# A change to a kernel

A Trainium2 kernel in raw Bass. Each change is traced through the code before it is run; then its result is given, and at the end why.

## The inputs

The reference program's inputs, by name, type and shape:

~~~text
x: float32 [32, 128, 128]
cond_256: float32 [32, 32]
cond_64: float32 [32, 64]
L0_cond_input_basis: float32 [32, 128]
L0_cond_mode_to_rank: float32 [32, 64]
L0_cond_output_basis: float32 [64, 128]
L0_attn_W_q: float32 [128, 128]
L0_attn_W_k: float32 [128, 128]
L0_attn_W_v: float32 [128, 128]
L0_attn_W_o: float32 [128, 128]
L0_attn_gn_weight: float32 [128]
L0_attn_gn_bias: float32 [128]
L0_cond2_rms_w: float32 [128]
L0_cond2_wg_W: float32 [128, 8]
L0_cond2_wg_b: float32 [8]
L0_cond2_gg_W: float32 [32, 8]
L0_cond2_gg_b: float32 [8]
L0_cond2_W1: float32 [8, 128, 256]
L0_cond2_b1: float32 [8, 256]
L0_cond2_W2: float32 [8, 256, 256]
L0_cond2_b2: float32 [8, 256]
L0_cond2_W3: float32 [8, 256, 128]
L0_cond2_b3: float32 [8, 128]
L0_ffn_w_gate: float32 [8, 128]
L0_ffn_W1: float32 [8, 128, 512]
L0_ffn_b1: float32 [8, 512]
L0_ffn_W2: float32 [8, 512, 128]
L0_ffn_b2: float32 [8, 128]
L1_cond_Wqkv: float32 [384, 128]
L1_cond_bqkv: float32 [384]
L1_cond_Wout: float32 [128, 128]
L1_cond_bout: float32 [128]
L1_cond_Wc1: float32 [128, 160]
L1_cond_bc1: float32 [128]
L1_cond_Wc2: float32 [16, 128]
L1_cond_bc2: float32 [16]
L1_cond_We1: float32 [128, 32]
L1_cond_be1: float32 [128]
L1_cond_We2: float32 [128, 128]
L1_cond_be2: float32 [128]
L1_cond_ln_g: float32 [128]
L1_cond_ln_b: float32 [128]
L1_attn_Wq: float32 [128, 1024]
L1_attn_Wk: float32 [128, 1024]
L1_attn_Wv: float32 [128, 1024]
L1_attn_Wb: float32 [128, 8]
L1_attn_Wa: float32 [128, 8]
L1_attn_A_log: float32 [8]
L1_attn_dt_bias: float32 [8]
L1_attn_Wg: float32 [128, 1024]
L1_attn_o_norm_w: float32 [128]
L1_attn_Wo: float32 [1024, 128]
L1_attn_W_fc: float32 [128, 512]
L1_attn_W_proj: float32 [512, 128]
L1_cond2_q_right: float32 [4, 32]
L1_cond2_spectral_gate: float32 [1, 1, 1, 32]
L1_ffn_W_in: float32 [128, 512]
L1_ffn_b_in: float32 [512]
L1_ffn_W_out: float32 [512, 128]
L1_ffn_b_out: float32 [128]
~~~

## The kernel

This version passes the check below. Parts that the changes do not touch are left out, as marked.

~~~python
from contextlib import ExitStack
import concourse.bass as bass
import numpy as np
from concourse import mybir
B = 32
T = 128
D = 128
GB = 4
GROUPS = B // GB
GT = GB * T
NE = 8
HALVES = 2
# ... lines 13 to 19 left out
AX = mybir.AxisListType
class Chain:
    def __init__(self, eng, sem):
        self.eng, self.sem, self.base, self.n = eng, sem, 0, 0
    def turn(self, it, per_turn, before=0):
        self.base, self.n = it * per_turn + before, 0
    def link(self, ins):
        ins.then_inc(self.sem, 1)
        self.n += 1
        self.eng.wait_ge(self.sem, self.base + self.n)
class Memory:
# ... lines 31 to 36 left out
    def sb(self, name, shape, dt=F32):
        return self.ctx.enter_context(self.nc.sbuf_tensor(f"{self.stage}_{name}", shape, dt))
    def ps(self, name, shape, dt=F32):
        return self.ctx.enter_context(self.nc.psum_tensor(f"{self.stage}_{name}", shape, dt))
# ... lines 41 to 56 left out
        last = nc.vector.max(g["t8"][:, b, :], g["p"][:, b, :])
# ... lines 58 to 61 left out
        last = nc.vector.match_replace(g["rest"][:, b, :], g["t8"][:, b, :], g["p"][:, b, :], 0.0)
# ... lines 63 to 65 left out
    rows = groups * GB
    g = {"rows": rows, "lg": m.sb("gate_logits", [128, rows, NE]), "p": m.sb("gate_weights", [128, rows, 2 * NE]),
         "mx": m.sb("gate_max", [128, rows]), "t8": m.sb("gate_top", [128, rows, 8]),
         "carry": m.sb("gate_carry", [128, 1]),
         "rest": m.sb("gate_rest", [128, rows, 2 * NE]), "cw": c["cw"]}
# ... lines 71 to 73 left out
def mixing_basis(nc, w, c, start_loads):
    K, R = 32, 64
# ... lines 76 to 86 left out
        prod = m.sb("prod", [K, R])
# ... lines 88 to 96 left out
        gram, folded, picked, spread, moved, products, sums, gate_rows, gate_bias, roots, chain, done = (
            m.sem(s) for s in ("gram", "folded", "picked", "spread", "moved", "products", "sums",
                               "gate_rows", "gate_bias", "roots", "chain", "done"))
# ... lines 100 to 116 left out
                nc.tensor.matmul(gb_ps[:], w["ones"][0:K, :], gg[:].rearrange("p b e -> p (b e)"), start=True, stop=False)
                nc.tensor.matmul(gb_ps[:], w["ones"][0:1, :], brow[:].rearrange("p b e -> p (b e)"),
                                 start=False, stop=True).then_inc(gate_bias, 1)
                with pe.Fori(0, R // 2 + 1) as turn:
                    pe.wait_ge(picked, turn + 1)
                    nc.tensor.matmul(row_ps[:].rearrange("p c r -> p (c r)"), w["ones"][0:R, 0:R + K],
                                     diag[:].rearrange("p c r -> p (c r)"), start=True, stop=True).then_inc(spread, 1)
                pe.wait_ge(products, 1)
                nc.tensor.matmul(sum_ps[:], w["ones"][0:K, 0:K], prod[:], start=True, stop=True).then_inc(sums, 1)
# ... lines 126 to 134 left out
                ch.link(nc.vector.scalar_tensor_tensor(a[0:R, :], w["ident"][0:R, 0:R], 1e-4, gram_ps[:], ALU.mult, ALU.add))
# ... lines 136 to 144 left out
                    nc.vector.tensor_tensor(diag[:], w["ident"][0:R, 0:R].unsqueeze(1).to_broadcast([R, 2, R]),
                                            a[0:R, bass.ds(turn * 2, 2)].unsqueeze(2).to_broadcast([R, 2, R]), ALU.mult).then_inc(picked, 1)
# ... lines 147 to 163 left out
                nc.vector.tensor_tensor(diag[:, 0, :], w["ident"][0:R, 0:R], cols[0:R, :], ALU.mult).then_inc(picked, 1)
# ... lines 165 to 173 left out
def retention(nc, w, c, dram):
    NH, HQ = 16, 4
    K, R = 32, 64
# ... lines 177 to 193 left out
        scale = m.sb("scale", [128, GB])
# ... lines 195 to 197 left out
        sq = m.sb("sq", [128, GT])
# ... lines 199 to 283 left out
                def values(u, half, b):
                    pe.wait_ge(v_kept, u + 1)
                    pe.wait_ge(p_made, (u * GB + b) * HD + 2 * HD)
                    pe.wait_ge(p3_made, u * GB + b + 1)
                    for k in range(HQ):
                        for i in range(HQ):
                            last = nc.tensor.matmul(y_ps[half][i * 32:(i + 1) * 32, b * T:(b + 1) * T],
                                                    vm[:, half, b, k * D + i * 32:k * D + (i + 1) * 32], pT[:, b % 2, i * HQ + k, :],
                                                    start=(k == 0), stop=(k == HQ - 1))
                    if b == GB - 1:
                        last.then_inc(y_made, 1)
# ... lines 295 to 308 left out
                        last = nc.tensor.matmul(tb[:, GB * NE + b:GB * NE + b + 1], sq[:, b * T:(b + 1) * T], w["ones"][:, 0:1],
                                                start=True, stop=True)
# ... lines 311 to 441 left out
                def residual(u, h, store, load):
                    dve.wait_ge(o_made, u + 1)
                    dve.wait_ge(res_in[h], load)
                    dve.wait_ge(x1_stored[h], store)
                    nc.vector.tensor_tensor(x1T[:, h, :], tb[:], xres[:, h, :], ALU.add).then_inc(x1_kept, 1)
# ... lines 447 to 511 left out
        upto = m.sb("upto", [128, NE, B])
# ... lines 513 to 515 left out
        tiles = m.sb("tiles", [128, NE])
# ... lines 517 to 528 left out
        rows = m.sb("rows", [128, 2, GB, D])
# ... lines 530 to 532 left out
        kept_made, counted, marked, added, mapped, turned, rows_kept, chain = (
            m.sem(s) for s in ("kept_made", "counted", "marked", "added", "mapped", "turned", "rows_kept", "chain"))
# ... lines 535 to 550 left out
                def turn(g):
                    pe.wait_ge(x_in[g], 16)
                    if g >= 2:
                        pe.wait_ge(rows_kept, g - 1)
                    for b in range(GB):
                        last = nc.tensor.transpose(turn_ps[g % 2][:, b, :], c["x1T"][:, g, b * T:(b + 1) * T], w["ident"][:])
                    last.then_inc(turned, 1)
                pe.wait_ge(kept_made, 1)
                by_pair = kept[:].rearrange("p e b -> p (e b)")
                nc.tensor.matmul(count_ps[:, 0, :], w["ones"][:], by_pair, start=True, stop=True)
                nc.tensor.matmul(count_ps[:, 1, :], w["below"][:], by_pair, start=True, stop=True).then_inc(counted, 1)
# ... lines 562 to 594 left out
                ch.link(nc.vector.tensor_tensor_scan(ends[:], w["ones"][:, 0:NE], tiles[:], 0.0, ALU.mult, ALU.add))
# ... lines 596 to 616 left out
                nc.vector.tensor_copy(c["place"][:], bounded[:])
# ... lines 618 to 661 left out
        turned, x_kept, staged, h1_made, h1_kept, h2_made, h2_kept, y_made, y_kept = (
            m.sem(s) for s in ("turned", "x_kept", "staged", "h1_made", "h1_kept", "h2_made", "h2_kept", "y_made", "y_kept"))
# ... lines 664 to 682 left out
                def turn(t):
                    pe.wait_ge(gathered[t % XR], 32 * (t // XR + 1))
                    if t >= 2:
                        pe.wait_ge(x_kept, t - 1)
                    for j in range(2):
                        last = nc.tensor.transpose(xT_ps[t % 2][:, j * 128:(j + 1) * 128], xg[:, t % XR, j * D:(j + 1) * D], w["ident"][:])
                    last.then_inc(turned, 1)
# ... lines 690 to 771 left out
        rows = m.sb("rows", [128, B, D])
# ... lines 773 to 777 left out
        mixed, turned, m_kept, stored, primed, chain = (m.sem(s) for s in ("mixed", "turned", "m_kept", "stored", "primed", "chain"))
# ... lines 779 to 791 left out
                def turn(u):
                    pe.wait_ge(mixed, (u + 1) * GB)
                    if u >= 2:
                        pe.wait_ge(m_kept, u - 1)
                    for b in range(GB):
                        last = nc.tensor.transpose(turn_ps[u % 2][:, b * T:(b + 1) * T], rows[:, u * GB + b, :], w["ident"][:])
                    last.then_inc(turned, 1)
# ... lines 799 to 846 left out
        turned, x_kept, staged, h_made, h_kept, y_made, y_kept = (
            m.sem(s) for s in ("turned", "x_kept", "staged", "h_made", "h_kept", "y_made", "y_kept"))
# ... lines 849 to 866 left out
                def turn(t):
                    pe.wait_ge(gathered[t % XR], 32 * (t // XR + 1))
                    if t >= 2:
                        pe.wait_ge(x_kept, t - 1)
                    for j in range(2):
                        last = nc.tensor.transpose(xT_ps[t % 2][:, j * 128:(j + 1) * 128], xg[:, t % XR, j * D:(j + 1) * D], w["ident"][:])
                    last.then_inc(turned, 1)
# ... lines 874 to 935 left out
        rows = m.sb("rows", [128, B, D])
# ... lines 937 to 941 left out
        mixed, turned, x_kept, padded, primed, chain = (m.sem(s) for s in ("mixed", "turned", "x_kept", "padded", "primed", "chain"))
# ... lines 943 to 964 left out
                        last = nc.tensor.transpose(turn_ps[u % 2][:, b * T:(b + 1) * T], rows[:, u * GB + b, :], w["ident"][:])
# ... lines 966 to 969 left out
                def residual(u):
                    dve.wait_ge(turned, u + 1)
                    if u >= 2:
                        dve.wait_ge(stored[u % 2], 16 * (u // 2))
                    nc.vector.tensor_tensor(x2T[:, u % 2, :], turn_ps[u % 2][:], c["x1T"][:, u, :], ALU.add).then_inc(x_kept, 1)
# ... lines 975 to 1004 left out
        first, r_kept, fp_made, var, root, normed, turned, turn_kept, logits, peak, exps, fa, nothing, stored, chain = (
            m.sem(s) for s in ("first", "r_kept", "fp_made", "var", "root", "normed", "turned", "turn_kept",
                               "logits", "peak", "exps", "fa", "nothing", "stored", "chain"))
# ... lines 1008 to 1022 left out
                nc.tensor.matmul(fp_ps[:], w["ones"][0:1, 0:B], w["be2"][:], start=False, stop=True).then_inc(fp_made, 1)
                pe.wait_ge(normed, 1)
                nc.tensor.transpose(fpT_ps[:], fp[:], w["ident"][0:B, 0:B]).then_inc(turned, 1)
# ... lines 1026 to 1061 left out
def field_attention(nc, w, c, dram):
    NH, HQ, GH = 16, 4, 8
    SCALE = HEAD_DIM ** -0.5
    EPS = 1e-6
    with ExitStack() as ctx:
# ... lines 1067 to 1085 left out
        sq = m.sb("sq", [128, GT])
        rt = m.sb("rt", [128, GT])
# ... lines 1088 to 1093 left out
        al = m.sb("al", [128, GROUPS, GB, GH])
# ... lines 1095 to 1109 left out
        with nc.Block() as block:
# ... lines 1111 to 1223 left out
                        last = nc.tensor.transpose(pt_ps[:, k, :], p[:, r, i * HQ + k, :], w["ident"][:])
# ... lines 1225 to 1297 left out
            def _(act):
# ... lines 1299 to 1313 left out
                def exp_scores(n, r, i):
                    act.wait_ge(s["peak"], n * HQ + i + 1)
                    for k in range(HQ):
                        h = i * HQ + k
                        last = nc.scalar.activation(p[:, r, h, :], s_ps[i][:, k, :], ACT.Exp, bias=nm[:, r, h:h + 1],
                                                    accum_out=zs[:, r, h:h + 1])
# ... lines 1320 to 1370 left out
            def _(dve):
# ... lines 1372 to 1445 left out
                before = ch.n
# ... lines 1447 to 1489 left out
def delta_rule(nc, w, dram):
    H, HH = 8, 4
    BL, NB = 32, 4
# ... lines 1493 to 1501 stand in the diff
        hv = m.sb("hv", [128, 2, T])
        aT = m.sb("aT", [128, 2, T])
        xo = m.sb("xo", [128, 2, T])
        al = m.sb("al", [128, 2, H * T])
        ball = m.sb("ball", [128, GROUPS + 1, GB * H])
# ... lines 1507 to 1512 stand in the diff
        qe = m.sb("qe", [128, RING, H])
        qn = m.sb("qn", [128, H])
        kn = m.sb("kn", [128, RING, H])
        ck = m.sb("ck", [128, H])
        dc = m.sb("dc", [128, 2, H, T])
        la = m.sb("la", [128, RING, H, 2 * T])
        ll = m.sb("ll", [128, BL, BL])
        dd = m.sb("dd", [128, BL, BL])
        prod = m.sb("prod", [128, BL * BL])
        di = m.sb("di", [128, 2, GB * H, T])
# ... lines 1523 to 1533 stand in the diff
        n_ps = m.ps("np", [128, GT])
        w_ps = m.ps("wp", [128, HH, T])
        k_rows, k_cols, q_cols = n_ps[:, 0:2 * T], n_ps[:, 256:256 + H], n_ps[:, 256 + H:256 + 2 * H]
# ... lines 1537 to 1545 stand in the diff
                self.n, self.two, self.four = t * RING + k, t * (RING // 2) + k // 2, t * (RING // GB) + k // GB
                self.half, self.pair, self.b, self.slot = k % 2, k // GB % 2, k % GB, k % RING
                self.group = bass.ds(self.four + 1, 1)
                self.group_v = bass.ds((t + 1) * (RING // GB) + (k // GB - 1), 1)
        def turns(eng, step, begin=lambda t: None):
            with eng.Fori(0, ROW_TURNS - 1) as t:
                begin(t)
                for k in range(RING):
                    step(t, k)
            begin(ROW_TURNS - 1)
            for k in range(RING):
                step(ROW_TURNS - 1, k)
        def looped(t):
            return not isinstance(t, int)
        heads = [slice(i * HH, (i + 1) * HH) for i in range(2)]
        with nc.Block() as block:
            @block.sync
            def _(sp):
# ... lines 1564 to 1591 left out
                def step(t, k):
# ... lines 1593 to 1638 left out
            def _(pe):
                def project(ps, p, heads):
                    for j, h in enumerate(heads):
# ... lines 1642 to 1651 stand in the diff
                        if p.n * 4 + i > 1:
                            pe.wait_ge(s["pre_kept"], p.n * 4 + i - 1)
                        project(z_ps[i % 2][:].rearrange("p (h a) t -> p h (a t)", a=2), p, range(2 * i, 2 * i + 2)).then_inc(s["pre_made"], 1)
                def norms(p, before=True):
                    pe.wait_ge(s["sq_kept"], p.n + 1)
# ... lines 1657 to 1663 left out
                def norm_columns(p):
                    pe.wait_ge(s["nrow_kept"], p.n + 1)
                    nc.tensor.matmul(k_cols, nrow[:, 0:T], w["headpick"][:], start=True, stop=True)
                    nc.tensor.matmul(q_cols, nrow[:, T:], w["headpick"][:], start=True, stop=True).then_inc(s["ncol_made"], 1)
# ... lines 1668 to 1675 left out
                def project_gate(r, i):
                    pe.wait_ge(s["v_kept"], r.n * 2 + i + 1)
                    nc.tensor.matmul(z_ps[i][:].rearrange("p h t -> p (h t)"), hv[:, r.half, :], w["dWg"][:, i * GT:(i + 1) * GT],
                                     start=True, stop=True).then_inc(s["g_made"], 1)
                def project_v(r, i):
                    if i == 0:
                        pe.wait_ge(hv_in[r.half], r.two * 16 + 16)
# ... lines 1683 to 1708 stand in the diff
                    last.then_inc(s["ot_made"], 1)
                def output(r):
                    pe.wait_ge(s["ot_kept"], r.n * 2 + 4)
                    for h in range(H):
                        last = nc.tensor.matmul(w_ps[:, 0, :], w["dWo"][:, h, :], oT[:, h, :], start=(h == 0), stop=(h == H - 1))
                    last.then_inc(s["wo_made"], 1)
                def step(t, k):
                    r, q, p, before = Row(t, k), Row(t, k + AHEAD), Row(t, k + AHEAD + 1), Row(t, k - 1)
                    if r.b == 0:
                        pe.wait_ge(inv_in[r.pair], (t + 1) * 16 * NB)
                    for i in range(2):
                        if looped(t) or k == 0:
                            pe.wait_ge(s["sq_kept"], r.n + AHEAD + 1)
# ... lines 1722 to 1765 stand in the diff
                            key_products(p, i)
# ... lines 1767 to 1772 stand in the diff
                    turn_output(last, i)
                output(last)
            @block.scalar
            def _(act):
                def square(p):
                    nc.scalar.activation(sq[:], kq[:, p.half, :, :], ACT.Square).then_inc(s["sq_kept"], 1)
# ... lines 1779 to 1785 left out
                def keep_kq(p, i):
                    act.wait_ge(s["kq_made"], (p.n - AHEAD - 1) * 2 + i + 1)
                    nc.scalar.activation(kq[:, p.half, heads[i], :], x_ps[i][:], ACT.Silu).then_inc(s["kq_kept"], 1)
                def keep_v(r):
                    for i in range(2):
                        act.wait_ge(s["v_made"], r.n * 2 + i + 1)
                        nc.scalar.activation(sv[:, heads[i], :], z_ps[i][:], ACT.Silu).then_inc(s["v_kept"], 1)
# ... lines 1793 to 1800 stand in the diff
                    keep_v(r)
# ... lines 1802 to 1863 stand in the diff
                def keep_rows(p):
                    ch.link(nc.vector.tensor_scalar(bt[:], ball[:].rearrange("p g h -> p (g h)")[:, bass.ds(p.n * H, H)], 0.0, None, ALU.add))
                    dve.wait_ge(s["n_made"], p.n + 1)
                    nc.vector.tensor_copy(nrow[:], k_rows).then_inc(s["nrow_kept"], 1)
                def keep_columns(p, squares, eps_q):
                    dve.wait_ge(s["ncol_made"], p.n + 1)
                    ch.link(nc.vector.tensor_scalar(squares, k_cols, EPS, None, ALU.add))
                    nc.vector.tensor_scalar(eps_q, q_cols, EPS, EPS * T, ALU.add, ALU.mult)
# ... lines 1872 to 1975 stand in the diff
    HT = 4
# ... lines 1977 to 1980 left out
    with ExitStack() as ctx:
# ... lines 1982 to 1985 left out
        sq = m.sb("sq", [128, GT])
# ... lines 1987 to 1997 left out
        qn = m.sb("qn", [128, 2])
# ... lines 1999 to 2010 left out
        carry = m.sb("carry", [128, 2])
# ... lines 2012 to 2044 left out
        with nc.Block() as block:
            @block.sync
            def _(sp):
                def load(g):
                    slot = bass.ds(g.n + 1, 1)
# ... lines 2050 to 2072 left out
            def _(pe):
# ... lines 2074 to 2081 left out
                def project(g):
                    pe.wait_ge(s["f2_low"], g.n + 2)
                    pe.wait_ge(s["f2_high"], g.n + 2)
                    pe.wait_ge(s["y_kept"], g.n + 1)
                    for j in range(HT):
                        last = nc.tensor.matmul(y_ps[:], w["Wproj"][:, j, :], f2[:, g.half, j, :], start=(j == 0), stop=(j == HT - 1))
                    last.then_inc(s["y_made"], 1)
# ... lines 2089 to 2177 left out
            def _(dve):
# ... lines 2179 to 2221 left out
                def residual(g):
                    dve.wait_ge(s["x3b_kept"], g.n + 1)
                    dve.wait_ge(s["y_made"], g.n + 1)
                    nc.vector.tensor_tensor(x3[:, g.half, :], y_ps[:], r2[:, g.half, :], ALU.mult).then_inc(s["y_kept"], 1)
                    dve.wait_ge(s["y_kept"], g.n + 2)
                    dve.wait_ge(s["xs_made"], g.n + 1)
                    nc.vector.tensor_tensor(x3[:, g.half, :], x3[:, g.half, :], xs[:, g.half, :], ALU.add).then_inc(s["x3_kept"], 1)
# ... lines 2229 to 2233 left out
                def scale(k):
# ... lines 2235 to 2274 left out
SHARED = {"ident": (128, 128), "ones": (128, 128), "mean": (128, 128)}
HEADS = {"headmask": (128, 16), "quartermask": (128, 4, 128), "condT": (32, 32)}
MIXING = {"raw": (32, 64), "OBT": (128, 64), "WqkvT": (128, 384), "wg1": (128, 8), "rms_w": (128, 1), "wgb": (1, 8),
# ... lines 2278 to 2281 left out
ROUTED = {"cw": ((128, NE, B), F32), "token": ((128, COLUMNS), U32), "place": ((128, 2, B), U32),
          "weight": ((128, 2, B), F32), "owner": ((1, TILES), I32)}
FIELDS = {"Wc1cT": (32, 128), "Wc1xT": (128, 128), "We1T": (32, 128), "We2T": (128, 128), "be2": (1, 128), "be1": (128, 1),
          "bc1": (128, 1), "lng": (32, 128), "lnb": (32, 128), "peT": (128, 128), "Alog": (128, 8), "WqT1": (128, 128),
# ... lines 2286 to 2292 stand in the diff
BASIS = ("raw", "OBT", "WqkvT", "ones", "wg1", "rms_w", "wgb", "ggb", "condT", "ggW", "ident")
KEPT = {"wg1": (128, 8), "obw": (64, 384), "gball": (128, GB + B, 8), "mtr": (32, 64), "c1b": (128, 2 * GB + B), "expA": (128, 8), "bqs": (128, 1)}
INPUTS = {"xT": (GROUPS + 2, 128, GT), **SHARED, **HEADS, **MIXING, **EXPERTS, **FIELDS, **DELTA, **LAST}
def program(nc, I, outT):
# ... lines 2297 to 2304 left out
    def place(ctx, names):
        for name, shape in names.items():
            w[name] = ctx.enter_context(nc.sbuf_tensor(f"w_{name}", shape, F32))
    first = {**MIXING, **SHARED, **HEADS}
# ... lines 2309 to 2355 left out
def laid_out(i):
    f = np.float32
    turned = lambda z: np.ascontiguousarray(z.T)
    column = lambda z: z[:, None]
    tiles = lambda z, n: z.reshape(n, 128, -1).transpose(1, 0, 2)
    rows = lambda z, n=128: np.broadcast_to(z[None], (n, z.shape[0]))
    behind = lambda z: np.concatenate([z, np.zeros((z.shape[0], GB), f)], 1)
    eye = np.eye(128, dtype=f)
# ... lines 2364 to 2400 left out
    a["bq"], a["bk"], a["bvb"] = column(bqkv[:D]), column(bqkv[D:2 * D]), rows(bqkv[2 * D:])
    a["bc2b"], a["bout"] = rows(i["L1_cond_bc2"]), column(i["L1_cond_bout"])
    a["eps6"], a["Alog"], a["dtb"] = np.full((128, 1), 1e-6, f), rows(i["L1_attn_A_log"]), rows(i["L1_attn_dt_bias"])
# ... lines 2404 to 2410 stand in the diff
    a["headpick"] = ((quarter == heads % 4) & (place == heads // 4)).astype(f)
    a["Wfc"], a["Wproj"] = i["L1_attn_W_fc"], tiles(i["L1_attn_W_proj"], 4)
    part = np.arange(4)[:, None] ^ np.arange(4)[None]
    spread = lambda q: q[part].transpose(0, 2, 1).reshape(128, 4)
# ... lines 2415 to 2435 left out
~~~

## The check

Each version is built for the chip and then run in the instruction-level simulator with its race detector on. The run must end, and the outputs must be finite and agree with the reference within bounds. A version can fail by a data race, a semaphore race, a deadlock, NaN or inf, wrong values, a read of memory that it has not written, or a refusal by the build. The simulator fills memory that was never written with NaN and refuses most reads of bytes that still belong to an earlier tile.

## Change 1, to the kernel above

~~~diff
--- before.py
+++ after.py
@@ -1493,9 +1493,10 @@
     AHEAD = RING = 8
     EPS = 1e-6
     ROW_TURNS = B // RING
-    ROWS = {(0, 0): (1, 8), (0, 1): (8, 12), (0, 2): (12, 15), (0, 3): (15, 17), (1, 0): (17, 19), (1, 1): (19, 21),
-            (1, 2): (21, 23), (1, 3): (23, 24), (2, 0): (24, 25), (2, 1): (25, 27), (2, 2): (27, 28), (2, 3): (28, 29),
-            (3, 0): (29, 30), (3, 1): (30, BL)}
+    PAIRS, WAVES = H // 2, H // 2 + NB - 2
+    def pieces(wave):
+        return [(pair, wave - pair + 1) for pair in range(PAIRS) if 1 <= wave - pair + 1 < NB]
+    SOLVED = [sum(len(pieces(v)) for v in range(wave)) for wave in range(WAVES + 1)]
     with ExitStack() as ctx:
         m = Memory(nc, ctx, "delta")
         hk = m.sb("hk", [128, 2, T])
@@ -1507,6 +1508,8 @@
         bt = m.sb("bt", [128, H])
         kq = m.sb("kq", [128, 2, H, 2 * T])
         sq = m.sb("sq", [128, H, 2 * T])
+        eye = m.sb("eye", [128, H, T])
+        minus = m.sb("minus", [128, 1])
         nrow = m.sb("nrow", [128, 2 * T])
         arg = m.sb("arg", [128, 2 * H])
         rt = m.sb("rt", [128, 2 * H])
@@ -1523,11 +1526,9 @@
         ct = m.sb("ct", [128, H, T])
         ad = m.sb("ad", [128, H, T])
         sv = m.sb("sv", [128, H, T])
-        z = m.sb("z", [128, H, T])
         gw = m.sb("gw", [128, H, T])
         og = m.sb("og", [128, H, T])
         oT = m.sb("oT", [128, H, T])
-        carry = m.sb("carry", [128, 2])
         ms = m.sb("ms", [128, H])
         x_ps = [m.ps(f"xp{i}", [128, HH, 2 * T]) for i in range(2)]
         z_ps = [m.ps(f"zp{i}", [128, HH, T]) for i in range(2)]
@@ -1537,9 +1538,9 @@
         ring2 = lambda name: [m.sem(f"{name}{i}") for i in range(2)]
         hk_in, hv_in, at_in, al_in, x_stored, lanes_out, inv_in = (ring2(n) for n in (
             "hk_in", "hv_in", "at_in", "al_in", "x_stored", "lanes_out", "inv_in"))
-        names = ("beta_in ll_in pre_made pre_kept pre_root inv_out primed kq_made kq_kept sq_kept n_made nrow_kept ncol_made ck_made diag_made kkq_made la_kept "
-                 "ca_made c_kept ad_kept g_made g_kept gw_made v_made v_kept r_made z_made z_kept o_made osq_kept og_kept "
-                 "arg_made root_made rs_made o_done ot_made ot_kept wo_made x_kept dd_made chain").split()
+        names = ("beta_in ll_in pre_made pre_kept pre_root inv_out primed folded kq_made kq_kept sq_kept n_made nrow_kept ncol_made ck_made kkq_made la_kept "
+                 "ca_made c_kept ad_kept g_made g_kept v_made v_kept low_made high_made z_made z_kept o_made osq_kept og_kept "
+                 "arg_made root_made rs_made o_done ot_made ot_kept wo_made x_kept dd_made chain inverting").split()
         s = {n: m.sem(n) for n in names}
         class Row:
             def __init__(self, t, k):
@@ -1642,10 +1643,17 @@
                         nc.tensor.matmul(ps[:, j, 0:T], w["dWk"][:, h * T:(h + 1) * T], hk[:, p.half, :], start=True, stop=True)
                         last = nc.tensor.matmul(ps[:, j, T:], w["dWq"][:, h * T:(h + 1) * T], hk[:, p.half, :], start=True, stop=True)
                     return last
-                def project_kq(p, i):
-                    if i == 0:
+                def project_kq(p, c):
+                    if c == 0:
                         pe.wait_ge(hk_in[p.half], p.two * 16 + 16)
-                    project(x_ps[i], p, range(i * HH, (i + 1) * HH)).then_inc(s["kq_made"], 1)
+                    if c % 2 == 0:
+                        pe.wait_ge(s["la_kept"], (p.n - 1) * 2 + c // 2 + 1)
+                    for h in (2 * c, 2 * c + 1):
+                        ps = x_ps[h // HH][:, h % HH, :]
+                        nc.tensor.matmul(ps[:, 0:T], w["dWk"][:, h * T:(h + 1) * T], hk[:, p.half, :], start=True, stop=True)
+                        last = nc.tensor.matmul(ps[:, T:], w["dWq"][:, h * T:(h + 1) * T], hk[:, p.half, :], start=True, stop=True)
+                    if c % 2 == 1:
+                        last.then_inc(s["kq_made"], 1)
                 def project_ahead(p):
                     pe.wait_ge(hk_in[p.half], p.two * 16 + 16)
                     for i in range(4):
@@ -1683,26 +1691,32 @@
                     pe.wait_ge(s["og_kept"], r.n * 2 + i + 1)
                     nc.tensor.matmul(z_ps[i][:].rearrange("p h t -> p (h t)"), hv[:, r.half, :], w["dWv"][:, i * GT:(i + 1) * GT],
                                      start=True, stop=True).then_inc(s["v_made"], 1)
-                def correct(r, round, i):
-                    if round == 0:
-                        pe.wait_ge(s["c_kept"], r.n * 2 + i + 1)
-                        pe.wait_ge(s["g_kept"], r.n * 2 + i + 1)
-                        pe.wait_ge(s["r_made"], r.n + 1)
+                def solve(r, wave):
+                    if wave == 0:
+                        pe.wait_ge(s["c_kept"], r.n * 2 + 1)
+                        pe.wait_ge(s["g_kept"], r.n * 2 + 1)
+                        pe.wait_ge(s["low_made"], r.n + 1)
                     else:
-                        pe.wait_ge(s["z_kept"], r.n * 6 + 2 * round + i - 1)
-                    for j, h in enumerate(range(i * HH, (i + 1) * HH)):
-                        last = nc.tensor.matmul(z_ps[i][:, j, :], ct[:, h, :], (z if round else sv)[:, h, :], start=True, stop=True)
+                        pe.wait_ge(s["z_kept"], r.n * SOLVED[-1] + SOLVED[wave])
+                    if wave == PAIRS // 2:
+                        pe.wait_ge(s["c_kept"], r.n * 2 + 2)
+                        pe.wait_ge(s["g_kept"], r.n * 2 + 2)
+                        pe.wait_ge(s["high_made"], r.n + 1)
+                    for j in range(2):
+                        for pair, g in pieces(wave):
+                            h = 2 * pair + j
+                            last = nc.tensor.matmul(z_ps[h // HH][g * BL:(g + 1) * BL, h % HH, :], ct[:, h, g * BL:(g + 1) * BL], sv[:, h, :],
+                                                    start=True, stop=True)
                     last.then_inc(s["z_made"], 1)
                 def attend(r, i):
-                    pe.wait_ge(s["z_kept"], r.n * 6 + i + 5)
+                    pe.wait_ge(s["z_kept"], r.n * SOLVED[-1] + (SOLVED[-1] if i else SOLVED[WAVES - PAIRS // 2 - 1] + 1))
                     pe.wait_ge(s["ad_kept"], r.n * 2 + i + 1)
                     for j, h in enumerate(range(i * HH, (i + 1) * HH)):
-                        last = nc.tensor.matmul(z_ps[i][:, j, :], ad[:, h, :], z[:, h, :], start=True, stop=True)
+                        last = nc.tensor.matmul(z_ps[i][:, j, :], ad[:, h, :], sv[:, h, :], start=True, stop=True)
                     last.then_inc(s["o_made"], 1)
                 def turn_output(r, i):
-                    if i == 0:
-                        pe.wait_ge(s["o_done"], r.n + 2)
-                    else:
+                    pe.wait_ge(s["o_done"], r.n * 2 + i + 3)
+                    if i == 1:
                         pe.wait_ge(s["ot_kept"], r.n * 2 + 3)
                     for j, h in enumerate(range(i * HH, (i + 1) * HH)):
                         last = nc.tensor.transpose(w_ps[:, j, :], og[:, h, :], w["ident"][:])
@@ -1722,44 +1736,35 @@
                         else:
                             pe.wait_ge(s["ad_kept"], (r.n - 1) * 2 + i + 1)
                         invert(r, i)
+                        if looped(t) and i == 0:
+                            norm_columns(q)
                     for i in range(2):
                         project_v(r, i)
-                    for i in range(2):
-                        if looped(t):
+                    if looped(t):
+                        for i in range(2):
                             pe.wait_ge(s["ad_kept"], r.n * 2 + i + 1)
                             key_products(q, i)
-                        if i == 0:
-                            project_gate(r, 0)
-                            project_gate(r, 1)
                     for i in range(2):
-                        correct(r, 0, i)
-                    if looped(t):
-                        pe.wait_ge(s["la_kept"], q.n * 2 + 1)
-                        project_kq(p, 0)
-                    turn_output(before, 0)
-                    for i in range(2):
-                        correct(r, 1, i)
-                    if looped(t):
-                        pe.wait_ge(s["la_kept"], q.n * 2 + 2)
-                        project_kq(p, 1)
+                        project_gate(r, i)
+                    for wave in range(WAVES):
+                        solve(r, wave)
+                        if wave == 0:
+                            turn_output(before, 0)
+                        elif looped(t) and wave <= 4:
+                            project_kq(p, wave - 1)
                     turn_output(before, 1)
                     for i in range(2):
-                        correct(r, 2, i)
+                        attend(r, i)
                     output(before)
                     if looped(t):
                         norms(p)
-                    for i in range(2):
-                        attend(r, i)
-                    if looped(t):
-                        norm_columns(p)
                 project_ahead(Row(0, 0))
                 for k in range(AHEAD + 1):
                     p = Row(0, k)
                     norms(p, k > 0)
                     if k < AHEAD:
                         project_ahead(Row(0, k + 1))
-                    norm_columns(p)
-                    if k < AHEAD:
+                        norm_columns(p)
                         for i in range(2):
                             if k:
                                 pe.wait_ge(s["la_kept"], 2 * k + i - 1)
@@ -1767,6 +1772,7 @@
                 pe.wait_ge(s["la_kept"], 2 * AHEAD)
                 pe.wait_ge(s["pre_kept"], 4 * AHEAD + 4)
                 pe.wait_ge(s["primed"], 1)
+                pe.wait_ge(s["folded"], 1)
                 turns(pe, step)
                 last = Row(ROW_TURNS - 1, RING - 1)
                 for i in range(2):
@@ -1793,8 +1799,27 @@
                 def turn_kept(r, i):
                     act.wait_ge(s["ot_made"], r.n * 2 + i + 3)
                     nc.scalar.copy(oT[:, heads[i], :], w_ps[:]).then_inc(s["ot_kept"], 1)
+                def scale_output(r):
+                    act.wait_ge(s["rs_made"], r.n + 2)
+                    for i in range(2):
+                        act.wait_ge(s["og_kept"], r.n * 2 + i + 3)
+                        for h in range(i * HH, (i + 1) * HH):
+                            last = nc.scalar.activation(og[:, h, :], og[:, h, :], ACT.Identity, scale=rt[:, H + h:H + h + 1])
+                        last.then_inc(s["o_done"], 1)
+                def scale_v(r):
+                    act.wait_ge(s["v_kept"], r.n * 2 + 2)
+                    for h in range(HH, H):
+                        last = nc.scalar.activation(sv[:, h, :], sv[:, h, :], ACT.Identity, scale=kn[:, r.slot, h:h + 1])
+                    last.then_inc(s["high_made"], 1)
+                def square_output(r, i):
+                    act.wait_ge(s["o_made"], r.n * 2 + i + 1)
+                    for j in range(HH):
+                        last = nc.scalar.activation(ad[:, i * HH + j, :], z_ps[i][:, j, :], ACT.Square, scale=T ** -0.5,
+                                                    accum_out=ms[:, i * HH + j:i * HH + j + 1])
+                    last.then_inc(s["osq_kept"], 1)
                 def step(t, k):
                     r, p, before = Row(t, k), Row(t, k + AHEAD + 1), Row(t, k - 1)
+                    scale_output(before)
                     for i in range(2):
                         act.wait_ge(s["c_kept"], r.n * 2 + i + 1)
                         nc.scalar.copy(ad[:, heads[i], :], x_ps[i][:, :, T:]).then_inc(s["ad_kept"], 1)
@@ -1802,62 +1827,61 @@
                     for i in range(2):
                         act.wait_ge(s["g_made"], r.n * 2 + i + 1)
                         nc.scalar.activation(gw[:, heads[i], :], z_ps[i][:], ACT.Silu).then_inc(s["g_kept"], 1)
+                    scale_v(r)
+                    turn_kept(before, 0)
                     if looped(t):
                         keep_kq(p, 0)
-                    turn_kept(before, 0)
-                    if looped(t):
                         keep_kq(p, 1)
                     turn_kept(before, 1)
                     if looped(t):
                         act.wait_ge(s["kq_kept"], (p.n - AHEAD - 1) * 2 + 2)
                         square(p)
                     for i in range(2):
-                        act.wait_ge(s["o_made"], r.n * 2 + i + 1)
-                        for j in range(HH):
-                            last = nc.scalar.activation(sq[:, i * HH + j, 0:T], z_ps[i][:, j, :], ACT.Square, scale=T ** -0.5,
-                                                        accum_out=ms[:, i * HH + j:i * HH + j + 1])
-                        last.then_inc(s["osq_kept"], 1)
-                    act.wait_ge(s["arg_made"], r.n + 2)
+                        square_output(r, i)
+                    act.wait_ge(s["arg_made"], r.n + 1)
                     nc.scalar.activation(rt[:], arg[:], ACT.Sqrt).then_inc(s["root_made"], 1)
                 for k in range(AHEAD + 1):
                     keep_ahead(Row(0, k))
-                act.wait_ge(s["arg_made"], 1)
+                act.wait_ge(s["ck_made"], AHEAD)
                 nc.scalar.activation(kn[:], kn[:], ACT.Sqrt).then_inc(s["pre_root"], 1)
-                nc.scalar.activation(rt[:, 0:H], arg[:, 0:H], ACT.Sqrt).then_inc(s["root_made"], 1)
                 turns(act, step)
+                last = Row(ROW_TURNS - 1, RING - 1)
+                scale_output(last)
                 for i in range(2):
-                    turn_kept(Row(ROW_TURNS - 1, RING - 1), i)
+                    turn_kept(last, i)
             @block.gpsimd
             def _(pool):
-                def diagonal(p):
-                    pool.wait_ge(s["ck_made"], p.n + 1)
-                    nc.gpsimd.tensor_tensor(dc[:, p.half, :, :], w["ident"][:].unsqueeze(1).to_broadcast([128, H, T]),
-                                            ck[:].unsqueeze(2).to_broadcast([128, H, T]), ALU.mult).then_inc(s["diag_made"], 1)
-                def scale_v(r):
-                    pool.wait_ge(s["v_kept"], r.n * 2 + 2)
-                    nc.gpsimd.tensor_tensor(sv[:], sv[:], kn[:, r.slot, :].unsqueeze(2).to_broadcast([128, H, T]),
-                                            ALU.mult).then_inc(s["r_made"], 1)
-                def step(t, k):
-                    r, p = Row(t, k), Row(t, k + AHEAD + 1)
-                    scale_v(r)
-                    pool.wait_ge(s["g_kept"], r.n * 2 + 2)
-                    nc.gpsimd.tensor_tensor(gw[:], gw[:], w["onw"][:].unsqueeze(1).to_broadcast([128, H, T]),
-                                            ALU.mult).then_inc(s["gw_made"], 1)
-                    pool.wait_ge(s["og_kept"], r.n * 2 + 4)
-                    pool.wait_ge(s["rs_made"], r.n + 1)
-                    nc.gpsimd.tensor_tensor(og[:], og[:], rt[:, H:].unsqueeze(2).to_broadcast([128, H, T]),
-                                            ALU.mult).then_inc(s["o_done"], 1)
-                    if looped(t):
-                        diagonal(p)
+                ch = Chain(pool, s["inverting"])
+                def inverses(p, before):
+                    if before:
+                        pool.wait_ge(s["inv_out"], p.four * 16)
+                    pool.wait_ge(s["ll_in"], p.four * 16 + 16)
+                    ch.link(nc.gpsimd.tensor_tensor(dd[:], ll[:].rearrange("p j i -> p i j"), minus[:].unsqueeze(2).to_broadcast([128, BL, BL]), ALU.mult))
+                    ch.link(nc.gpsimd.tensor_tensor(dd[:].rearrange("p i j -> p (i j)")[:, 0:BL * BL:BL + 1], w["ones"][:, 0:BL], w["ones"][:, 0:BL], ALU.mult))
+                    for a in range(1, BL - 1):
+                        below = BL - 1 - a
+                        pr = prod[:, 0:below * a].rearrange("p (i j) -> p i j", j=a)
+                        ch.link(nc.gpsimd.tensor_tensor(pr, ll[:, a, a + 1:].unsqueeze(2).to_broadcast([128, below, a]),
+                                                        dd[:, a, 0:a].unsqueeze(1).to_broadcast([128, below, a]), ALU.mult))
+                        last = nc.gpsimd.tensor_tensor(dd[:, a + 1:, 0:a], dd[:, a + 1:, 0:a], pr, ALU.subtract)
+                        if a < BL - 2:
+                            ch.link(last)
+                        else:
+                            last.then_inc(s["dd_made"], 1)
+                ch.link(nc.gpsimd.memset(minus[:], -1.0))
                 nc.gpsimd.memset(di[:], 0.0)
                 nc.gpsimd.memset(xo[:], 0.0)
                 nc.gpsimd.memset(og[:], 0.0).then_inc(s["primed"], 1)
-                pool.wait_ge(s["primed"], 1)
-                pool.sem_inc(s["o_done"], 1)
-                for k in range(AHEAD + 1):
-                    diagonal(Row(0, k))
-                pool.wait_ge(s["pre_root"], 1)
-                turns(pool, step)
+                start = ch.n
+                inverses(Row(0, 0), False)
+                before = ch.n
+                each = before - start
+                with pool.Fori(0, ROW_TURNS - 1) as t:
+                    ch.turn(t, 2 * each, before)
+                    for k in (GB, 2 * GB):
+                        inverses(Row(t, k), True)
+                ch.turn(0, 0, before + each * 2 * (ROW_TURNS - 1))
+                inverses(Row(ROW_TURNS - 1, GB), True)
             @block.vector
             def _(dve):
                 ch = Chain(dve, s["chain"])
@@ -1872,104 +1896,79 @@
                     ch.link(nc.vector.reciprocal(ck[:], squares))
                     nc.vector.tensor_tensor(ck[:], ck[:], bt[:], ALU.mult).then_inc(s["ck_made"], 1)
                 def decays(p):
-                    dve.wait_ge(s["diag_made"], p.n + 1)
                     dve.wait_ge(al_in[p.half], p.two * 16 + 16)
                     dcf = dc[:, p.half, :, :].rearrange("p h t -> p (h t)")
-                    ch.link(nc.vector.tensor_tensor_scan(dcf, al[:, p.half, :], dcf, 0.0, ALU.mult, ALU.add))
-                def keep_la(p):
-                    for i in range(2):
-                        dve.wait_ge(s["kkq_made"], p.n * 2 + i + 1)
-                        nc.vector.tensor_tensor(la[:, p.slot, heads[i], :].rearrange("p h (a t) -> p h a t", t=T),
-                                                x_ps[i][:].rearrange("p h (a t) -> p h a t", t=T),
-                                                dc[:, p.half, heads[i], :].unsqueeze(2).to_broadcast([128, HH, 2, T]), ALU.mult).then_inc(s["la_kept"], 1)
-                def inverses(p, first, end, before):
-                    if first == 1:
-                        dve.wait_ge(s["ll_in"], p.four * 16 + 16)
-                        if before:
-                            dve.wait_ge(s["inv_out"], p.four * 16)
-                    for i in range(first, end):
-                        pr = prod[:, 0:i * i].rearrange("p (j a) -> p j a", a=i)
-                        ch.link(nc.vector.tensor_tensor(pr, dd[:, 0:i, 0:i].rearrange("p a j -> p j a"),
-                                                        ll[:, 0:i, i].unsqueeze(1).to_broadcast([128, i, i]), ALU.mult))
-                        last = nc.vector.tensor_reduce(dd[:, i, 0:i], pr, AX.X, ALU.add, negate=True)
-                        if i < BL - 1:
-                            ch.link(last)
-                        else:
-                            last.then_inc(s["dd_made"], 1)
+                    ch.link(nc.vector.tensor_tensor_scan(dcf, al[:, p.half, :], eye[:].rearrange("p h t -> p (h t)"), 0.0, ALU.mult, ALU.add))
+                def keep_la(p, i):
+                    dve.wait_ge(s["ck_made"], p.n + 1)
+                    dve.wait_ge(s["kkq_made"], p.n * 2 + i + 1)
+                    by_kind = lambda ap: ap.rearrange("p (a t) -> p a t", t=T)
+                    for j, h in enumerate(range(i * HH, (i + 1) * HH)):
+                        last = nc.vector.scalar_tensor_tensor(by_kind(la[:, p.slot, h, :]), by_kind(x_ps[i][:, j, :]), ck[:, h:h + 1],
+                                                              dc[:, p.half, h, :].unsqueeze(1).to_broadcast([128, 2, T]), ALU.mult, ALU.mult)
+                    last.then_inc(s["la_kept"], 1)
+                def scale_v(r):
+                    dve.wait_ge(s["v_kept"], r.n * 2 + 1)
+                    nc.vector.tensor_tensor(sv[:, heads[0], :], sv[:, heads[0], :], kn[:, r.slot, heads[0]].unsqueeze(2).to_broadcast([128, HH, T]),
+                                            ALU.mult).then_inc(s["low_made"], 1)
+                def solve(r, wave):
+                    dve.wait_ge(s["z_made"], r.n * WAVES + wave + 1)
+                    if wave == PAIRS // 2:
+                        dve.wait_ge(s["high_made"], r.n + 1)
+                    for pair, g in pieces(wave):
+                        rows, two, at = slice(g * BL, (g + 1) * BL), slice(2 * pair, 2 * pair + 2), slice(2 * pair % HH, 2 * pair % HH + 2)
+                        nc.vector.tensor_tensor(sv[rows, two, :], sv[rows, two, :], z_ps[2 * pair // HH][rows, at, :], ALU.subtract).then_inc(s["z_kept"], 1)
                 def residual(r):
                     dve.wait_ge(s["wo_made"], r.n + 2)
                     dve.wait_ge(at_in[r.half], (r.two + 1 + r.half) * 16)
                     dve.wait_ge(x_stored[r.half], (r.two + 1 + r.half) * 16)
                     nc.vector.tensor_tensor(xo[:, r.half, :], aT[:, r.half, :], w_ps[:, 0, :], ALU.add).then_inc(s["x_kept"], 1)
                 def step(t, k):
-                    r, q, p, before = Row(t, k), Row(t, k + AHEAD), Row(t, k + AHEAD + 1), Row(t, k - 1)
-                    group = Row(t, (k // GB + 1) * GB)
-                    def part(place):
-                        if (k % GB, place) in ROWS and (looped(t) or k < GB):
-                            inverses(group, *ROWS[k % GB, place], True)
-                    def correct(round):
-                        for i in range(2):
-                            dve.wait_ge(s["z_made"], r.n * 6 + 2 * round + i + 1)
-                            nc.vector.tensor_tensor(z[:, heads[i], :], sv[:, heads[i], :], z_ps[i][:], ALU.subtract).then_inc(s["z_kept"], 1)
+                    r, q, before = Row(t, k), Row(t, k + AHEAD), Row(t, k - 1)
+                    if looped(t):
+                        keep_rows(q)
                     for i in range(2):
                         dve.wait_ge(s["ca_made"], r.n * 2 + i + 1)
                         nc.vector.tensor_tensor(ct[:, heads[i], :], x_ps[i][:, :, 0:T],
                                                 w["offblock"][:].unsqueeze(1).to_broadcast([128, HH, T]), ALU.mult).then_inc(s["c_kept"], 1)
+                        if looped(t) and i == 0:
+                            keep_columns(q, arg[:, 0:H], qn[:])
                     if looped(t):
                         decays(q)
-                    part(0)
+                        keep_la(q, 0)
+                    scale_v(r)
                     if looped(t):
-                        keep_la(q)
-                    correct(0)
-                    part(1)
-                    correct(1)
-                    part(2)
-                    correct(2)
-                    residual(before)
-                    part(3)
-                    if looped(t):
-                        keep_rows(p)
+                        keep_la(q, 1)
+                    for wave in range(WAVES):
+                        solve(r, wave)
                     for i in range(2):
                         dve.wait_ge(s["osq_kept"], r.n * 2 + i + 1)
-                        if i == 0:
-                            dve.wait_ge(s["gw_made"], r.n + 1)
                         nc.vector.tensor_tensor(og[:, heads[i], :], z_ps[i][:], gw[:, heads[i], :], ALU.mult).then_inc(s["og_kept"], 1)
-                    last = nc.vector.tensor_tensor(arg[:, H:], ms[:], qe[:, r.slot, :], ALU.add)
+                    nc.vector.tensor_tensor(arg[:, H:], ms[:], qe[:, r.slot, :], ALU.add).then_inc(s["arg_made"], 1)
+                    residual(before)
                     if looped(t):
-                        ch.link(last)
+                        dve.wait_ge(s["arg_made"], r.n + 1)
+                        nc.vector.tensor_copy(qe[:, r.slot, :], qn[:])
+                    dve.wait_ge(s["root_made"], r.n + 1)
+                    if looped(t):
                         nc.vector.tensor_copy(kn[:, r.slot, :], rt[:, 0:H])
-                        nc.vector.tensor_copy(qe[:, r.slot, :], qn[:])
-                        keep_columns(p, arg[:, 0:H], qn[:])
-                        last = nc.vector.memset(carry[:, r.half:r.half + 1], 0.0)
-                    last.then_inc(s["arg_made"], 1)
-                    dve.wait_ge(s["root_made"], r.n + 2)
                     nc.vector.reciprocal(rt[:, H:], rt[:, H:]).then_inc(s["rs_made"], 1)
                 nc.vector.memset(arg[:], 1.0)
-                ch.link(nc.vector.memset(dd[:], 0.0))
-                ch.link(nc.vector.memset(dd[:].rearrange("p i j -> p (i j)")[:, 0:BL * BL:BL + 1], 1.0))
+                nc.vector.memset(rt[:], 1.0).then_inc(s["rs_made"], 1)
+                ch.link(nc.vector.tensor_copy(eye[:], w["ident"][:].unsqueeze(1).to_broadcast([128, H, T])))
+                nc.vector.tensor_scalar(w["dWo"][:], w["dWo"][:], w["onw"][:], None, ALU.mult).then_inc(s["folded"], 1)
                 dve.sem_inc(s["og_kept"], 2)
                 dve.wait_ge(s["beta_in"], 16)
-                for k in range(AHEAD + 1):
+                for k in range(AHEAD):
                     p = Row(0, k)
-                    def part(place):
-                        n = (k - GB) * 3 + place
-                        if 0 <= n < len(ROWS):
-                            inverses(Row(0, 0), *list(ROWS.values())[n], False)
+                    decays(p)
                     keep_rows(p)
-                    part(0)
-                    if k == AHEAD:
-                        keep_columns(p, arg[:, 0:H], qn[:])
-                    else:
-                        keep_columns(p, kn[:, p.slot, :], qe[:, p.slot, :])
-                        part(1)
-                        decays(p)
-                        keep_la(p)
-                        part(2)
-                for n in range((AHEAD - GB) * 3 + 1, len(ROWS)):
-                    inverses(Row(0, 0), *list(ROWS.values())[n], False)
-                nc.vector.memset(carry[:, 1:2], 0.0).then_inc(s["arg_made"], 1)
+                    keep_columns(p, kn[:, p.slot, :], qe[:, p.slot, :])
+                    for i in range(2):
+                        keep_la(p, i)
+                dve.wait_ge(s["pre_root"], 1)
                 before = ch.n
-                links = RING * 5 + RING // GB * (2 * BL - 3)
+                links = RING * 4
                 turns(dve, step, lambda t: ch.turn(t, links, before))
                 residual(Row(ROW_TURNS - 1, RING - 1))
 def last_layer(nc, w, dram):
@@ -2286,7 +2285,7 @@
           "WkT1": (128, 128), "WvT1": (128, 128), "bq": (128, 1), "bk": (128, 1), "bvb": (128, 128), "Wc2T": (128, 16),
           "bc2b": (128, 16), "WoutT": (128, 128), "bout": (128, 1), "eps6": (128, 1), "Wba": (128, 16), "dtb": (128, 8)}
 DELTA = {"dWq": (128, 1024), "dWk": (128, 1024), "dWv": (128, 1024), "dWg": (128, 1024), "dWo": (128, 8, 128),
-         "onw": (128, 128), "offblock": (128, 128), "headrow": (128, 2, 32), "headpick": (128, 8)}
+         "onw": (128, 1), "offblock": (128, 128), "headrow": (128, 2, 32), "headpick": (128, 8)}
 LAST = {"Wfc": (128, 512), "Wproj": (128, 4, 128), "qleft_all": (128, 32), "qright": (128, 4), "qleft": (128, 4),
         "right_sign": (128, 4), "left_sign": (128, 4), "sgate": (128, 1), "same": (128, 128), "WinT": (128, 4, 128),
         "Wout2": (128, 4, 128), "bin": (128, 4), "bout2": (128, 1)}
@@ -2404,7 +2403,7 @@
     a["Wba"] = np.concatenate([i["L1_attn_Wb"], i["L1_attn_Wa"]], 1)
     for k in "qkvg":
         a["dW" + k] = i["L1_attn_W" + k]
-    a["dWo"], a["onw"] = tiles(i["L1_attn_Wo"], 8), rows(i["L1_attn_o_norm_w"])
+    a["dWo"], a["onw"] = tiles(i["L1_attn_Wo"], 8), column(i["L1_attn_o_norm_w"])
     a["offblock"] = (block[None] > block[:, None]).astype(f)
     a["headrow"] = np.broadcast_to(np.eye(32, dtype=f)[:2][None], (128, 2, 32))
     quarter, place, heads = np.arange(128)[:, None] // 32, np.arange(128)[:, None] % 32, np.arange(8)[None]
~~~

### Trace

1. Hunks, in order.
- ROWS goes; PAIRS=4, WAVES=6, `pieces` and SOLVED arrive.
- SBUF `eye` and `minus` are added; `z` and `carry` are removed.
- Semaphores `diag_made`, `gw_made`, `r_made` go; `folded`, `low_made`, `high_made`, `inverting` arrive.
- PE: `project_kq` is in four parts, `solve` replaces `correct`, and `norm_columns(q)` moves to the next step.
- ACT: gains `scale_output`, `scale_v` (upper heads) and `square_output` into `ad`.
- Pool: now does the block inverses; its scaling of `og` and its wait on `primed` are gone.
- DVE: `keep_la` uses `ck` and `dc`, lower `sv` scaling is here, and links become RING*4.
- `onw` becomes (128, 1), folded into `dWo`.

2. Wave table. `pieces` gives wave 0: (0,1); 1: (0,2),(1,1); 2: (0,3),(1,2),(2,1); 3: (1,3),(2,2),(3,1); 4: (2,3),(3,2); 5: (3,3). SOLVED = [0,1,3,6,9,11,12]. DVE increments `z_kept` once per piece, 12 per row. Each wave w after wave 0 waits 12n+SOLVED[w], so DVE's reads of `z_ps` and writes of `sv` in the earlier waves have finished. Pair 2 enters at wave 2 = PAIRS//2, where the waits for `c_kept`, `g_kept` and `high_made` stand. `attend(r, 0)` waits 12n+7, but PE has already passed 12n+11; the bank z_ps[0] is read last by piece (1,3), number 7. `attend(r, 1)` waits 12n+12. Output partitions 32, 64, 96 match column tiles, and both DVE inputs start in the same quadrant. Each group is a single matmul, so cleared written bits disturb no open sum.

3. Is `sv` overwritten too early by the next row? `project_v` for row n waits `og_kept` 2n+i+1; with the initial 2 that is half i of row n-1, whose product followed `osq_kept` and `o_made`. Closed by that chain.

4. `x_ps` turns: `invert`, `ct` by DVE, `ad` by ACT after `c_kept`, `key_products` after `ad_kept`, `keep_la`, then `project_kq`. Part c=0 waits `la_kept` 2(p.n-1)+1, c=2 waits +2; q.n = p.n-1, so these match. Increments at c=1 and c=3 match the two waits in `keep_kq`. The next `invert` waits `sq_kept` r.n+9, which follows both `keep_kq` calls. Ordered.

5. Norms. The prologue runs norms for rows 0..8 and columns for 0..7; step 0 takes q=8. `keep_rows(q)` finds `n_made` 9. `ck_made` reaches q.n+1 before `keep_la`. The rest of `norms` is left out; nothing is concluded from it.

6. Chain counts. DVE per looped step: `keep_rows` 1, `keep_columns` 2, `decays` 1, so 4, and RING*4 = 32 fits. Pool: 2 + 30 + 29 = 61 per inverse; base 62 + 122t, final 62 + 366. Groups: 0, then two per turn for three turns, then group 7: eight in all. `Row(t, 8).four` = 2t+2 agrees with the waits on `ll_in` and `inv_out`.

7. Inverse values. Start dd[i,j] = -ll[j,i], diagonal 1; for a=1..30 subtract ll[a,i]*dd[a,j]. This is the old recurrence in another order. The upper part gets -ll of entries below the diagonal; the scan with identity leaves those zero provided `al` starts each head with zero, which is data left out. The scan itself is the old one with the factor `ck` moved into `keep_la`.

8. `arg`, `rt`, `kn`. `arg_made` now counts n+1 for row n; ACT waits n+1. `root_made` n+1 and `rs_made` n+2 (the memset gives 1) agree with `scale_output(before)`, which waits n+1. The `kn` copy follows `high_made`, waited in wave 2, so ACT's read is over.

9. `ad` as scratch: `square_output(r, i)` writes its half after `o_made` for that half, so PE has read it. The next `ad` copy follows `c_kept` of the next row, after DVE saw `osq_kept`. No conflict.

10. `og` at the first step. Pool writes `nc.gpsimd.memset(og[:], 0.0).then_inc(s["primed"], 1)`. ACT at t=0, k=0 starts with `scale_output(before)`, before = row -1. Its waits are `rs_made` >= 1 and `og_kept` >= 1, then 2. The first comes from `nc.vector.memset(rt[:], 1.0)`, the second from `dve.sem_inc(s["og_kept"], 2)`. Neither DVE instruction follows a wait on Pool. Then ACT reads and writes og[:, h, :].

11. Does another path order Pool's memset before that? ACT earlier waits `ck_made` >= 8, from DVE, which needs `ncol_made` and `kkq_made` from PE. PE's `pe.wait_ge(s["primed"], 1)` stands after its prologue, so those increments do not carry it. DVE's prologue waits `beta_in`, `al_in`, PE's products and `pre_root`, none from Pool. In the old code `og` was scaled by Pool itself after `pool.wait_ge(s["primed"], 1)`; that wait went with the block. The only remaining possibility is a SyncE wait on `primed` ahead of the prologue loads, in left-out lines. The printed lines give no edge. The Trainium skill's overview states that the engines are independent and only semaphores order them. The memset comes after `di` and `xo` memsets, usually early in time, but time is not an order to a race detector.

12. First `turn_output(before, i)` waits `o_done` 1+i, given by ACT; PE itself has `primed`. DVE's first `og` write follows `o_made` from PE after `primed`. Only the ACT access is exposed.

13. Deadlock check on a middle step: DVE's `residual(before)` needs `wo_made`, PE `output(before)` needs `ot_kept`, ACT `turn_kept` needs `o_done` of the row before, given at ACT's step start from `rs_made` of the row before. No cycle. `w_ps` is rewritten only after `o_done`, which follows the previous `residual` on DVE.

14. Folding: `dWo` is scaled per partition by `onw`, the value index of `oT`; PE waits `folded`. Space shrinks slightly. The fault met first is the ACT access to `og` in step 10, unordered with Pool's memset. The forecast is a data race, held back only by unprinted SyncE lines.

Verdict before the run: it fails with a data race (chance of passing: 37 in 100).

### Result

The version passed the check. It also gave the right result on a Trainium2 chip.

## Why change 1 passed

A near version failed with a data race:

~~~text
RaceCondition: Single-core race (core 0)
READ(delta_ck) without proper synchronization with prior op WRITE(delta_ck) which is DVE instruction #2215, but this READ is only synchronized with DVE instructions through #2214.
Prior Instruction I-15420 : DVE TensorTensor wait:S[delta_chain]>=5 out=[dt.float32@delta_ck_set:[[8, 128], [1, 8]]] in=[dt.float32@delta_ck_set:[[8, 128], [1, 8]], dt.float32@delta_bt_set:[[8, 128], [1, 8]]] op=AluOpType.mult  update:S[delta_ck_made]++1
[cut]
~~~

From that version to this one (the hunks that bear on the fault; 3 others are left out):

~~~diff
--- before.py
+++ after.py
@@ -1898,4 +1901,5 @@
                     ch.link(nc.vector.tensor_tensor_scan(dcf, al[:, p.half, :], eye[:].rearrange("p h t -> p (h t)"), 0.0, ALU.mult, ALU.add))
                 def keep_la(p, i):
+                    dve.wait_ge(s["ck_made"], p.n + 1)
                     dve.wait_ge(s["kkq_made"], p.n * 2 + i + 1)
                     by_kind = lambda ap: ap.rearrange("p (a t) -> p a t", t=T)
~~~

The easiest break is on the Vector engine itself. `keep_columns` ends with the multiply that writes `ck` and increments `ck_made`, with no chain link. `keep_la` then takes `ck[:, h:h + 1]` as a scalar. In the prologue the line that orders them is `dve.wait_ge(s["ck_made"], p.n + 1)`, 1 to 8; in the steps the same line waits q.n + 1 (9 for the first looped row).

The near version has the same multiply but lacks that wait. Its message names the TensorTensor on `ck` and `bt` with `delta_chain` at 5. The links count to 5 at row 0: `eye`, the scan, `bt`, the squares, the reciprocal. The unnamed reader is likely `keep_la` of that row. Its other wait, `kkq_made`, comes from PE, and the printed PE lines show no wait on `ck_made` that could pass the order on.

The deciding rule is in the message: the read is synchronised only through #2214, while the write is #2215. The Trainium skill's VectorE page agrees: DRAIN does not make a same-engine read after write safe, and a fresh [P,1] scalar was read stale. The old `keep_la` never read `ck`; Pool's `diagonal` did, behind its own `ck_made` wait.

The trace in hindsight. Steps 10 and 11 turned an order that could not be established into the forecast. They assumed no edge from Pool's `memset(og[:], 0.0)` to ACT's first `scale_output(before)`. The run reported no race there, so the passing version does not have this second fault as the checker sees it. The printed lines do not show the ordering edge; step 11 itself named unprinted SyncE lines as a possible source. It was wrong to call them the only remaining possibility, and step 14 repeated this: lines of the PE block (such as 1657 to 1663) and of the ACT block (1779 to 1785) are left out too, so the printed code cannot exclude an edge there.

Step 5 is where the real risk was passed over: "`ck_made` reaches q.n+1 before `keep_la`". It gave a count but quoted neither the unlinked multiply nor the new wait, and skipped the prologue rows, where the multiply and the scalar read are adjacent Vector instructions. Setting `then_inc(s["ck_made"], 1)` beside `dve.wait_ge(s["ck_made"], p.n + 1)` would have closed it before the run.

The other counts hold on recount: SOLVED ends in 12, `attend(r, 0)` waits for 12n+7, each Pool inverse has 61 links, and Vector has 4 per looped step.

To carry over. When a change moves the reader of a buffer onto the engine that writes it, check that a wait that covers the write (here, on the writer's own semaphore) or an explicit drain stands before the read. This matters most for a [P,1] scalar read by the next Vector instruction.
